# Paged sliding-window attention followed by token mixing and conditional low-rank layers

A Trainium2 kernel in raw Bass, and a series of changes to it. Each change is traced through the code, then its result is given.

The kernel first projects and stores new keys and values for 16 tiles of 128 tokens, two sequences per tile, and builds lookup tables for the conditional weights. A loop over 32 blocks then transposes gathered keys, forms scores in `sbk`, takes the softmax on the vector and scalar engines, transposes probabilities through `tb` and accumulates attention in `ob`. At odd blocks the tile before is mixed along its tokens and goes through a folded weight and low-rank factors, mostly in `gb`. In the query, output and folded-weight products each fp32 operand is split into a rounded f32r high half and a residue, so that three matmul products stand in for one. Every engine runs its own in-order queue, and counted semaphores order the uses of SBUF buffers and of the eight PSUM banks.

## The inputs

The reference program's inputs, by name, type and shape:

~~~text
x: float32 [32, 64, 512]
itok_Bx257_0_4111: int32 [32, 257]
itok_B_37_3939: int32 [32]
itok_B_0_7: int32 [32]
itok_B_0_3: int32 [32]
itok_B_0_6: int32 [32]
L0_cond_Wq: float32 [512, 512]
L0_cond_Wk: float32 [256, 512]
L0_cond_Wv: float32 [256, 512]
L0_cond_Wo: float32 [512, 512]
L0_cond_q_norm_scale: float32 [64]
L0_cond_k_norm_scale: float32 [64]
L0_cond_k_blocks: float32 [4112, 4, 16, 64]
L0_cond_v_blocks: float32 [4112, 4, 16, 64]
L1_cond_weights: float32 [8, 64, 64]
L2_cond_W_base: float32 [512, 512]
L2_cond_Wt: float32 [512, 512]
L2_cond_A: float32 [4, 16, 512]
L2_cond_B_w: float32 [4, 512, 16]
L2_cond_Wp: float32 [512, 512]
L2_cond_scaling: float32 [4]
L3_cond_W: float32 [512, 512]
L3_cond_A: float32 [8, 16, 512]
L3_cond_Bm: float32 [8, 512, 16]
L3_cond_scalings: float32 [8]
~~~

## The kernel

This version passes the check below. Parts that the changes do not touch are left out, as marked.

~~~python
import concourse.bass as bass
from concourse import mybir
from contextlib import ExitStack
import numpy as np
NB, NT, D = 32, 64, 512
G, HD = 4, 64
BLOCK, WINDOW, NSLOT = 16, 256, 257
NPOOL = 16 * NSLOT
TILES = NB // 2
C = D // 128
WS = 21
NW = 5
WX = WS + NW
WK = WS * BLOCK
CH = 3
KP = WK // CH
SP_ = KP // BLOCK
NE2, NE3, RANK = 4, 8, 16
STAGES = 3
WINDOWS = 5
NONE = 1 << 20
NEG = 1.0e30
SHIFT = 271
WIN_COLS = 32 * WS
TABLE_ROWS = NB * NSLOT + WS - WS + 4
_WIDTHS = [[("ident", 128), ("same_batch", 128), ("of3", NE3)],
           [("order", NW * NW * NB), ("off", 1), ("toff", NW * BLOCK), ("code", 1), ("ones", NB)],
           [("inv", 32), ("tpos", 1), ("win", 1)]]
CONST, NCONST = {}, [0, 0, 0]
# ... lines 30 to 33 left out
def constants():
    t = [np.zeros((rows, n), np.float32) for rows, n in zip((128, NB, 128), NCONST)]
    def put(name, a):
        k, c, w = CONST[name]
        t[k][:a.shape[0], c:c + w] = a.reshape(a.shape[0], w)
# ... lines 39 to 56 left out
    return t[0], t[1], t[2], masks
def after(eng, sem, value):
    if value > 0:
        eng.wait_ge(sem, value)
def build(nc, xt, xtok, kvrows, wkv, wq, wo, qs, ks, w1, wbn, wt, a2t, b2t, wpt, s2, w3, a3t, b3t, s3,
          table, kvl, subj, ad2, ad3, const, constf, conste, masks, out):
    f32, i32, f16, f32r = mybir.dt.float32, mybir.dt.int32, mybir.dt.float16, mybir.dt.float32r
    ALU, ACT, AX = mybir.AluOpType, mybir.ActivationFunctionType, mybir.AxisListType.X
    ctx = ExitStack()
    with ctx:
        def sb(name, shape, dt=f32):
            return ctx.enter_context(nc.sbuf_tensor(name, shape, dt))
        def sem(name):
            return ctx.enter_context(nc.semaphore(name))
        newkv = nc.dram_tensor("newkv", [NB * NT + 1, 2 * G * HD], f32).ap()
        newkv_t = newkv[1:NB * NT + 1, :].rearrange("(n p) f -> n p f", p=128)
        utab2 = nc.dram_tensor("utab2", [NE3 * NE2, RANK, 2, 512], f32).ap()
        utab3 = nc.dram_tensor("utab3", [NE3, RANK, 2, 512], f32).ap()
        ttab2 = nc.dram_tensor("ttab2", [NE2, 128, C, 2 * RANK], f32).ap()
        ttab3 = nc.dram_tensor("ttab3", [NE3, 128, C, 2 * RANK], f32).ap()
        wtab = nc.dram_tensor("wtab", [8, NT, NT], f32).ap()
        cst = [sb("cst", [128, NCONST[0]]), sb("cst_few", [NB, NCONST[1]]), sb("cst_first", [128, NCONST[2]])]
        def con(name, rows=128):
            k, c, w = CONST[name]
            return cst[k][0:rows, c:c + w]
# ... lines 82 to 91 left out
        def part(rows, words, dt=f32):
            v = windows[0:rows, at[0]:at[0] + words]
            at[0] += words
            return v if dt == f32 else v.bitcast(dt)
# ... lines 96 to 150 left out
        def early(name, shape, dt=f32):
            return early_ctx.enter_context(nc.sbuf_tensor(name, shape, dt))
# ... lines 153 to 166 left out
        xo = [sb(f"xo{i}", [128, 512]) for i in range(2)]
        zh, zl = sb("zh", [128, 128], f32r), sb("zl", [128, 128], f32r)
        zsum = sb("zsum", [128, 2 * C * 512 - 7 * 512 - 256])
        prob = [sb(f"prob{i}", [128, G, WK]) for i in range(3)]
        kt_s = [[sb(f"kt_s{i}{p}", [128, WK]) for p in range(2)] for i in range(2)]
        pt_s = [sb(f"pt_s{i}", [KP, CH, 128]) for i in range(G)]
        mask = [sb(f"mask{i}", [128, WK]) for i in range(3)]
        ot_s = [sb(f"ot_{w}", [128, 4, 128], f32r) for w in ("hi", "lo")]
        xtok_s = [stage[0], stage[2]]
        x2 = sb("x2", [128, 2, C, 128], f32r)
        x2_s = [x2[:, i] for i in range(2)]
        tsel = [sb(f"tsel{i}", [128, C, 4, 2 * RANK], f32r) for i in range(2)]
        u2p = [[x2[:, i].rearrange("p c t -> p (c t)") for i in range(2)],
               [ot_s[i][:].rearrange("p k t -> p (k t)") for i in range(2)],
               [tsel[i][:].rearrange("p c v r -> p (c v r)") for i in range(2)],
               [u2c[i].bitcast(f32r) for i in range(2)]]
        b3p = [prob[2][:].rearrange("p g k -> p (g k)")[:, 512 * i:512 * i + 512].bitcast(f32r) for i in range(2)]
        banks = ctx.enter_context(nc.psum_tensor("banks", [128, 8, 512], f32))
        bank = [banks[:, i] for i in range(8)]
        sbk = bank[0:4]
        tb = bank[4:6]
        ob = bank[6]
        gb = bank[7]
        names = """l_first l_const l_few l_kvc l_kv l_ad l_scale l_table l_wbn l_w3 l_low l_wt l_wpt l_low3 l_w1tab
            set_dve zeroed row0_stored slot_ready blk_ready blkd_ready blkrow_mm blkrow_ev covered same_ready later_ready
            lose_mm wcode_ready win_mm rows_ready idx_ready tab_ready scale_ready sin_done qtab_ready meta_ready w1_ident
            ka_mm k_sq k_vc k_ss k_ms k_rstd k_t2 k_n k_rot
            wb_ident w3_ident split_hi split_lo up_mm up_ev t2_mm t2_hi t2_ev t3_mm t3_hi t3_ev ct_mm ct_ev u2f_mm u2f_ev
            b3_scaled b3_hi b3_parts b3_stored comb_mm comb_ev u2_hi u2_parts wf_mm wf_hi wf_ev u_stored
            xq_hi xq_lo q_mm q_sq q_ss q_ms q_rstd q_t2 q_n q_rot qt_mm qt_ev
            kt_mm kt_ev s_mm negs_ready exp_done rinv_ready norm_done pt_mm pt_ev pv_mm ot_hi ot_lo
            wo_mm x1_ready l1_mm x2_hi x2_lo z_mm z_clear z_hi z_ready out_mm xo_ready""".split()
        S = {n: sem(n) for n in names}
        l_wkv = [sem(f"l_wkv{i}") for i in range(C)]
        l_stage = [sem(f"l_stage{i}") for i in range(STAGES)]
        l_xt = [sem(f"l_xt{i}") for i in range(4)]
        l_mask = [sem(f"l_mask{i}") for i in range(3)]
        l_w1 = [sem(f"l_w1{i}") for i in range(2)]
        l_tsel = [sem(f"l_tsel{i}") for i in range(2)]
        l_usel = [sem(f"l_usel{i}") for i in range(2)]
        l_xtok = [sem(f"l_xtok{i}") for i in range(2)]
        kv_stored = [sem(f"kv_stored{i}") for i in range(2)]
        stored = [sem(f"stored{i}") for i in range(2)]
        kv_in = [sem(f"kv_in{i}") for i in range(WINDOWS)]
        block = ctx.enter_context(nc.Block())
        splits = [(w[0][:, c], w[1][:, c], src[:, c]) for w, src in ((wq_s, wq), (wo_s, wo)) for c in range(C)]
        PAIRS = TILES // 2
        HW = WX * NB // 2
        HR = WIN_COLS // 2
        def x_count(t):
            return 1 if t == 0 else 4 + t // 4 + (1 if t % 4 else 0)
# ... lines 218 to 224 left out
        def qb(t):
            return gb if t == 0 else sbk[3]
        end = TILES - 1
        def end_attn(h):
            return ob[:].rearrange("p (u k t) -> p u k t", u=2, k=4)[:, :, 2 * h:2 * h + 2]
        def end_project(h):
            return (sbk[0], sbk[3])[h][:, 0:256]
        def end_out(h):
            return (sbk[2], ob)[h][:, 0:256]
        def end_tokens(o, h):
            return o[:, 2 * h:2 * h + 2].rearrange("p k (u t) -> p u k t", u=2)
        def end_mixed(h):
            return (sbk[1], tb[1])[h][:, 0:256].rearrange("p (c t) -> p c t", c=2)
        def kpair(i):
            return banks[:, 2 * (i % 3):2 * (i % 3) + 2]
        @block.sync
        def _(sp):
            sp.dma_start(wkv_s[:, 0], wkv[:, 0]).then_inc(l_wkv[0], 16)
            sp.dma_start(xt_s[0][:], xt[0]).then_inc(l_xt[0], 16)
            for c in range(1, C):
                sp.dma_start(wkv_s[:, c], wkv[:, c]).then_inc(l_wkv[c], 16)
# ... lines 246 to 249 left out
            def load_split(k):
                after(sp, S["split_lo"], k - STAGES + 1)
                sp.dma_start(stage[k % STAGES][:], splits[k][2]).then_inc(l_stage[k % STAGES], 16)
            def load_keys_x(i):
                for n in (2 * i + 4, 2 * i + 5):
                    sp.wait_ge(S["ka_mm"], n - 3)
                    if n == 4:
                        sp.wait_ge(S["xq_lo"], 1)
                    sp.dma_start(xt_s[n % 4][:], xt[n]).then_inc(l_xt[n % 4], 16)
            def store_pair(i):
                sp.wait_ge(S["k_rot"], i + 1)
                sp.wait_ge(S["k_vc"], i + 1)
                for a in range(2):
                    sp.dma_start(newkv_t[2 * i + a], kvo[i % 2][:, a]).then_inc(kv_stored[i % 2], 16)
            def load_rows(dst, src, name):
                for c in range(C):
                    sp.dma_start(dst[:, c], src[:, c]).then_inc(S[name], 16)
            def spread_rows():
                sp.wait_ge(S["rows_ready"], 1)
                for s in range(SP_):
                    sp.dma_start(idx_all[BLOCK * s:BLOCK * s + BLOCK].rearrange("p (k c) b -> p k c b", k=2),
                                 rows.rearrange("p k (c s b) -> p k c s b", c=CH, s=SP_)[:, :, :, s, :]).then_inc(S["idx_ready"], 16)
# ... lines 272 to 289 left out
            load_keys_x(5)
            sp.dma_start(a3_s[:], a3t).then_inc(S["l_low3"], 16)
            load_rows(wbn_s, wbn, "l_wbn")
            store_pair(5)
# ... lines 294 to 300 left out
            def load_x(t):
                if t < 4:
                    sp.wait_ge(S["ka_mm"], TILES)
                else:
                    sp.wait_ge(S["xq_lo"], t - 3)
                sp.dma_start(xt_s[t % 4][:], xt[t]).then_inc(l_xt[t % 4], 16)
            def load_mask(b):
                after(sp, S["negs_ready"], 4 * (b - 2))
                o = sp.value_load(offi[0:1, b:b + 1], min_val=0, max_val=SHIFT)
                sp.dma_start(mask[b % 3][:], masks[:, bass.ds(o, WK)]).then_inc(l_mask[b % 3], 16)
            def load_tile(t):
                i = t % 2
                after(sp, S["l1_mm"], t - 1)
                for u in range(2):
                    s = sp.value_load(subj_s[0:1, 2 * t + u:2 * t + u + 1], min_val=0, max_val=7)
                    h = slice(64 * u, 64 * u + 64)
                    sp.dma_start(w1i[i][h, h], wtab[bass.ds(s, 1)].rearrange("a c n -> (a c) n")).then_inc(l_w1[i], 16)
                after(sp, S["out_mm"], t - 1)
                if t == 0:
                    sp.wait_ge(S["wf_mm"], C)
                for u in range(2):
                    a2 = sp.value_load(ad2_s[0:1, 2 * t + u:2 * t + u + 1], min_val=0, max_val=NE2 - 1)
                    a3 = sp.value_load(ad3_s[0:1, 2 * t + u:2 * t + u + 1], min_val=0, max_val=NE3 - 1)
                    a23 = sp.value_load(pair_s[0:1, 2 * t + u:2 * t + u + 1], min_val=0, max_val=NE2 * NE3 - 1)
                    for l, tab, a in ((0, ttab2, a2), (1, ttab3, a3)):
                        sp.dma_start(tsel[i][:, :, 2 * u + l].bitcast(f32),
                                     tab[bass.ds(a, 1)].rearrange("a p c r -> (a p) c r")).then_inc(l_tsel[i], 16)
                    for l, tab, a in ((0, utab2, a23), (1, utab3, a3)):
                        sp.dma_start(usel[i][64 * u + 32 * l:64 * u + 32 * l + 32].bitcast(f32),
                                     tab[bass.ds(a, 1)].to_broadcast([2, RANK, 2, 512])).then_inc(l_usel[i], 16)
            sp.wait_ge(S["meta_ready"], 2)
            load_x(1)
            for i in range(2):
                sp.wait_ge(kv_stored[i], 32 * (PAIRS // 2))
            for b in range(3):
                load_mask(b)
            load_x(2)
            load_x(3)
            load_split(6)
            load_split(7)
            sp.wait_ge(S["w1_ident"], 1)
            sp.dma_start(wtab.rearrange("s c d -> c s d"), w1tab[:]).then_inc(S["u_stored"], 16)
            sp.wait_ge(S["t2_ev"], 1)
            sp.dma_start(ttab2.rearrange("e p c r -> p e (c r)"), t2tab[:].bitcast(f32).rearrange("p e c h r -> p e (c h r)")).then_inc(S["u_stored"], 16)
            sp.wait_ge(S["t3_ev"], 1)
            sp.dma_start(ttab3.rearrange("e p c r -> p e (c r)"), t3tab[:].bitcast(f32).rearrange("p e c h r -> p e (c h r)")).then_inc(S["u_stored"], 16)
            sp.wait_ge(S["b3_parts"], 1)
# ... lines 348 to 350 left out
            def store_tables():
                for j in range(NE3 // 2):
                    sp.wait_ge(S["u2_parts"], j + 1)
                    for v in range(2):
                        sp.dma_start(utab2[8 * j:8 * j + 8, :, v], u2p[j][v].bitcast(f32)).then_inc(S["u_stored"], 16)
                sp.wait_ge(S["u_stored"], 16 * 11)
                sp.wait_ge(S["b3_stored"], 32)
            def load_tokens(t):
                after(sp, S["x1_ready"], t - 1)
                sp.dma_start(xtok_s[t % 2][:], xtok[t]).then_inc(l_xtok[t % 2], 16)
            load_tokens(0)
            for k in range(NB):
                t = k // 2
                if k >= 1 and k + 2 < NB:
                    load_mask(k + 2)
                if k == 1:
                    store_tables()
                    load_tile(0)
                if k % 2 == 0:
                    if k:
                        load_tile(t)
# ... lines 372 to 381 left out
        def _(pool):
            P = nc.gpsimd
            P.memset(half[:], -0.5)
            P.memset(qt_s[1][:], 0.0)
            for i in range(2):
                P.memset(w1i[i][:], 0.0)
            P.memset(psum_p[0][:], 0.0).then_inc(S["zeroed"], 1)
            pool.wait_ge(S["zeroed"], 1)
            P.dma_start(newkv[0:1, :], qt_s[1][127:128]).then_inc(S["row0_stored"], 16)
            pool.wait_ge(S["slot_ready"], 1)
            for i in range(2):
                P.indirect_dma_start(blk_i[i][:], None, table, bass.IndirectOffsetOnAxis(ap=slots[:, i:i + 1], axis=0),
                                     bounds_check=NB * NSLOT + 3, oob_is_err=False).then_inc(S["l_table"], 16)
            pool.wait_ge(S["l_table"], 32)
            P.tensor_copy(blk[:, 0:WS], blk_i[0][:])
            P.tensor_copy(blk[:, WS:WX], blk_i[1][:, 0:NW]).then_inc(S["blk_ready"], 1)
            pool.wait_ge(S["blk_ready"], 1)
            pool.wait_ge(S["l_const"], 16)
            P.tensor_tensor(blkd.rearrange("p (s b) -> p s b", b=NB), blk[:].unsqueeze(2).to_broadcast([NB, WX, NB]),
                            con("ident", NB)[:, 0:NB].unsqueeze(1).to_broadcast([NB, WX, NB]), ALU.mult).then_inc(S["blkd_ready"], 1)
            def root(w, value, i):
                pool.wait_ge(S[w + "_ms"], value)
                P.tensor_tensor(rstd[i][:], ms[:], half[:], ALU.pow).then_inc(S[w + "_rstd"], 1)
            def split_low(k):
                pool.wait_ge(S["split_hi"], k + 1)
                P.tensor_tensor(splits[k][1], stage[k % STAGES][:], splits[k][0].bitcast(f32), ALU.subtract).then_inc(S["split_lo"], 1)
# ... lines 408 to 413 left out
            root("k", 3, 0)
            pool.wait_ge(S["blkrow_ev"], 2)
            for j in range(NW - 2, NW):
                last = P.tensor_scalar(same[:, j, :], blkrow, blk[:, WS + j:WS + j + 1], None, ALU.is_equal)
            last.then_inc(S["same_ready"], 1)
            split_low(0)
            root("k", 4, 0)
# ... lines 421 to 440 left out
            gather(1, 0)
            pool.wait_ge(S["row0_stored"], 16)
            for i in range(2):
                pool.wait_ge(kv_stored[i], 32 * (PAIRS // 2))
# ... lines 445 to 449 left out
            def root_query(t):
                root("q", t + 1, 1)
# ... lines 452 to 465 left out
        def _(act):
            A = nc.scalar
# ... lines 468 to 472 left out
            def xq_high(t):
                act.wait_ge(l_xt[t % 4], 16 * x_count(t))
                after(act, S["q_mm"], t)
                A.activation(xq_s[0][:], xt_s[t % 4][:], ACT.Copy).then_inc(S["xq_hi"], 1)
            act.wait_ge(S["tab_ready"], 1)
            A.activation(sinx[:], rest[:], ACT.Sin)
# ... lines 479 to 481 left out
            def key_pair(i):
# ... lines 483 to 486 left out
                after(act, kv_stored[i % 2], 32 * (i // 2))
                A.activation(kvo[i % 2][:, :, 256:512], kpair(i)[:, :, 256:512], ACT.Copy).then_inc(S["k_vc"], 1)
            def split_high(k):
                act.wait_ge(l_stage[k % STAGES], 16 * (k // STAGES + 1))
                A.activation(splits[k][0], stage[k % STAGES][:], ACT.Copy).then_inc(S["split_hi"], 1)
            def evac(dst, src, ready, done, value=1):
                act.wait_ge(S[ready], value)
                A.activation(dst, src, ACT.Copy).then_inc(S[done], 1)
            key_pair(0)
            for d, s in ((subj_s, subj), (ad2_s, ad2), (ad3_s, ad3)):
# ... lines 497 to 513 left out
            after(act, S["k_ss"], 7)
            A.activation(sq[:], gb[:].rearrange("p (h d) -> p h d", h=8), ACT.Square).then_inc(S["q_sq"], 1)
            act.wait_ge(S["q_ss"], 1)
            key_pair(7)
# ... lines 518 to 522 left out
            def keys_ev(b):
                for p in range(2):
                    act.wait_ge(S["kt_mm"], 2 * b + p + 1)
                    after(act, S["s_mm"], 4 * (b - 2) + 2 * p + 2)
                    A.activation(kt_s[b % 2][p][:], sbk[p][:, 0:WK], ACT.Copy).then_inc(S["kt_ev"], 1)
            def exps(b, g):
                act.wait_ge(S["negs_ready"], 4 * b + g + 1)
                after(act, S["norm_done"], 4 * (b - 2) + g + 1)
                pr = prob[b % 3][:, g, :]
                A.activation(pr, pr, ACT.Exp, bias=negmax[:, g:g + 1], scale=-1.0,
                             accum_out=psum_p[b % 2][:, g:g + 1]).then_inc(S["exp_done"], 1)
            def probs_ev(b, g):
                act.wait_ge(S["pt_mm"], 4 * b + g + 1)
                after(act, S["pv_mm"], b)
                A.activation(pt_s[g][:], tb[g % 2][0:KP, 0:CH * 128].rearrange("p (c q) -> p c q", c=CH),
                             ACT.Copy).then_inc(S["pt_ev"], 1)
            def attn_high(t):
                act.wait_ge(S["pv_mm"], 2 * t + 2)
                after(act, S["wo_mm"], t)
                if t == 0:
                    act.wait_ge(S["u_stored"], 16 * 11)
                A.activation(ot_s[0][:].rearrange("p k (u t) -> p u k t", u=2), ob[:].rearrange("p (u k t) -> p u k t", u=2, k=4),
                             ACT.Copy).then_inc(S["ot_hi"], 1)
            def query_square(t):
                act.wait_ge(S["q_mm"], t + 1)
# ... lines 548 to 551 left out
            def queries_ev(t):
                act.wait_ge(S["qt_mm"], t + 1)
                after(act, S["s_mm"], 8 * (t - 1))
                A.activation(qt_s[t % 2][:], sbk[2][:], ACT.Copy).then_inc(S["qt_ev"], 1)
            def mixed_high(t):
                act.wait_ge(S["l1_mm"], t + 1)
                after(act, S["out_mm"], t)
                if t == 0:
                    act.wait_ge(S["u_stored"], 16 * 11)
                A.activation(x2_s[0], gb[:].rearrange("p (c t) -> p c t", c=C), ACT.Copy).then_inc(S["x2_hi"], 1)
            def out_ev(t):
                act.wait_ge(S["out_mm"], t + 1)
                after(act, stored[t % 2], 16 * (t // 2))
                A.activation(xo[t % 2][:], gb[:], ACT.Copy).then_inc(S["xo_ready"], 1)
            def store_out(t):
                act.wait_ge(S["xo_ready"], t + 1)
                act.dma_start(out[t], xo[t % 2][:]).then_inc(stored[t % 2], 16)
            def fold_high(k):
                act.wait_ge(S["wf_mm"], k + 1)
                A.activation(wf_s[0][:, k], (gb if k else ob)[:], ACT.Copy).then_inc(S["wf_hi"], 1)
            queries_ev(0)
            evac(t3tab[:, :, :, 0].rearrange("p e c r -> p c e r"), tb[1][:].rearrange("p (c e r) -> p c e r", c=C, e=NE3), "t3_mm", "t3_hi")
            evac(ct[:], tb[0][:, 0:64], "ct_mm", "ct_ev")
            keys_ev(0)
            act.wait_ge(S["u2f_mm"], 1)
            A.activation(u2f, gb[:], ACT.Copy, scale=s2_s[:]).then_inc(S["u2f_ev"], 1)
            for g in range(G):
                exps(0, g)
# ... lines 580 to 629 left out
            A.activation(ot_s[0][:].rearrange("p k (u t) -> p u k t", u=2), ob[:].rearrange("p (u k t) -> p u k t", u=2, k=4),
                         ACT.Copy).then_inc(S["ot_hi"], 1)
            out_ev(end - 1)
            store_out(end - 1)
            for h in range(2):
                act.wait_ge(S["l1_mm"], TILES + h)
                act.wait_ge(S["out_mm"], end)
                A.activation(x2_s[0][:, 2 * h:2 * h + 2], end_mixed(h), ACT.Copy).then_inc(S["x2_hi"], 1)
            for h in range(2):
                act.wait_ge(S["out_mm"], TILES + h)
                after(act, stored[1], 16 * (end // 2))
                A.activation(xo[1][:, 256 * h:256 * h + 256], end_out(h), ACT.Copy).then_inc(S["xo_ready"], 1)
        @block.vector
        def _(dve):
            V = nc.vector
            n_set = [0]
            def link(ins):
                n_set[0] += 1
                ins.then_inc(S["set_dve"], 1)
                dve.wait_ge(S["set_dve"], n_set[0])
            dve.wait_ge(S["l_kvc"], 16)
            link(V.tensor_scalar(kvc[:, 1:2], kvc[:, 0:1], 4, None, ALU.arith_shift_right))
# ... lines 652 to 656 left out
            link(V.tensor_tensor(kvcf[:, 4:5], kvcf[:, 0:1], con("win", NB), ALU.add))
            V.tensor_copy(slots[:], kvcf[:, 3:5]).then_inc(S["slot_ready"], 1)
            link(V.scalar_tensor_tensor(kvcf[:, 5:6], kvcf[:, 0:1], -16.0, kvcf[:, 1:2], ALU.mult, ALU.add))
            dve.wait_ge(S["l_kv"], 16)
# ... lines 661 to 668 left out
            MAGIC = 1.5 * 2.0 ** 23
# ... lines 670 to 683 left out
            link(V.scalar_tensor_tensor(cover[:], wt_tok[:], float(NT), wt_ge[:], ALU.is_lt, ALU.mult))
            V.scalar_tensor_tensor(code[:], wt_tok[:], con("code", NB), cover[:], ALU.add, ALU.mult).then_inc(S["covered"], 1)
            dve.wait_ge(S["l_scale"], 32)
            V.tensor_scalar(nscale["q"][:], nscale["q"][:], 1.0, None, ALU.add)
# ... lines 688 to 716 left out
            def index_first():
                dve.wait_ge(S["blkrow_ev"], 2)
                for j in range(NW - 2):
                    last = V.tensor_scalar(same[:, j, :], blkrow, blk[:, WS + j:WS + j + 1], None, ALU.is_equal)
                link(last)
            def index_later():
                dve.wait_ge(S["same_ready"], 1)
                V.tensor_tensor(later, same[:, :, WIN_COLS:], con("order", NB).rearrange("p (j e) -> p j e", j=NW),
                                ALU.mult).then_inc(S["later_ready"], 1)
            def index_code():
                dve.wait_ge(S["lose_mm"], 1)
                V.scalar_tensor_tensor(wcode[:], bank[6][0:NB, 0:NW * BLOCK], 0.0, code[:], ALU.is_equal, ALU.mult).then_inc(S["wcode_ready"], 1)
            def index_rows():
                dve.wait_ge(S["win_mm"], 1)
# ... lines 731 to 740 left out
            def meta():
                link(V.tensor_scalar(w0f[:], k0f[:], -16.0, 0.0, ALU.add, ALU.max))
                link(V.scalar_tensor_tensor(w0f[:], w0f[:], 16.0, kvf[:], ALU.mult, ALU.subtract))
                V.tensor_scalar(offi[:], w0f[:], float(SHIFT), None, ALU.add).then_inc(S["meta_ready"], 1)
                dve.wait_ge(S["l_ad"], 16 * 5)
                V.tensor_copy(adf[:, 0, :], ad2_s[:])
                link(V.tensor_copy(adf[:, 1, :], ad3_s[:]))
                link(V.scalar_tensor_tensor(adf[:, 2, :], adf[:, 1, :], float(NE2), adf[:, 0, :], ALU.mult, ALU.add))
                V.tensor_copy(pair_s[:], adf[:, 2, :]).then_inc(S["meta_ready"], 1)
                dve.wait_ge(S["l_w1tab"], 16)
                V.tensor_tensor(w1tab[:], w1tab[:], con("ident", NT)[:, 0:NT].unsqueeze(1).to_broadcast([NT, 8, 64]), ALU.add).then_inc(S["w1_ident"], 1)
# ... lines 752 to 762 left out
            key_pair(6)
            def low(hi, dst, src, ready, value, done):
                dve.wait_ge(S[ready], value)
                V.tensor_tensor(dst, src, hi.bitcast(f32), ALU.subtract).then_inc(S[done], 1)
            def split_low(k):
                dve.wait_ge(S["split_lo"], k)
                low(splits[k][0], splits[k][1], stage[k % STAGES][:], "split_hi", k + 1, "split_lo")
            def query_first(t):
                dve.wait_ge(S["q_sq"], t + 1)
                dve.wait_ge(S["k_rot"], min(7 + t, PAIRS))
                after(dve, S["q_rot"], t)
                src = qb(t)[:].rearrange("p (h d) -> p h d", h=8)
                cos, sin = (x["q"][:, t:t + 1, :] for x in (costab, sintab))
                V.tensor_tensor(t1[:], src, cos.to_broadcast([128, 8, 64]), ALU.mult)
                V.tensor_tensor(t2[:, :, 0:32], src[:, :, 32:64], sin[:, :, 0:32].to_broadcast([128, 8, 32]), ALU.mult)
                V.tensor_tensor(t2[:, :, 32:64], src[:, :, 0:32], sin[:, :, 32:64].to_broadcast([128, 8, 32]), ALU.mult).then_inc(S["q_t2"], 1)
            def query_sums(t):
                V.reduce_sum(ss[:], sq[:], AX).then_inc(S["q_ss"], 1)
                dve.wait_ge(S["q_ss"], t + 1)
                V.tensor_scalar(ms[:], ss[:], 1.0 / HD, 1e-6, ALU.mult, ALU.add).then_inc(S["q_ms"], 1)
                dve.wait_ge(S["q_t2"], t + 1)
                V.tensor_tensor(t1[:], t1[:], t2[:], ALU.add).then_inc(S["q_n"], 1)
# ... lines 785 to 805 left out
            def b3_split():
                dve.wait_ge(S["b3_scaled"], 1)
                V.tensor_copy(b3p[0], b3_s[:]).then_inc(S["b3_hi"], 1)
                dve.wait_ge(S["b3_hi"], 1)
                V.tensor_tensor(b3p[1], b3_s[:], b3p[0].bitcast(f32), ALU.subtract).then_inc(S["b3_parts"], 1)
            def combined_low(j):
                if j == 3:
                    dve.wait_ge(S["u2_parts"], 2)
                low(u2p[j][0], u2p[j][1], u2c[j], "u2_hi", j + 1, "u2_parts")
            def xq_low(t):
                low(xq_s[0][:], xq_s[1][:], xt_s[t % 4][:], "xq_hi", t + 1, "xq_lo")
# ... lines 817 to 823 left out
            xq_low(1)
            low(t3tab[:, :, :, 0].rearrange("p e c r -> p c e r"), t3tab[:, :, :, 1].rearrange("p e c r -> p c e r"),
                tb[1][:].rearrange("p (c e r) -> p c e r", c=C, e=NE3), "t3_hi", 1, "t3_ev")
            dve.wait_ge(S["ct_ev"], 1)
            V.tensor_tensor(ctm, ct[:].unsqueeze(1).to_broadcast([128, NE3, 64]),
                            con("of3").unsqueeze(2).to_broadcast([128, NE3, 64]), ALU.mult).then_inc(S["ct_ev"], 1)
            def soft(b, g):
                dve.wait_ge(l_mask[b % 3], 16 * (b // 3 + 1))
                if b == 2 and g == 0:
                    dve.wait_ge(S["b3_stored"], 32)
                dve.wait_ge(S["s_mm"], 4 * b + g + 1)
                after(dve, S["exp_done"], 4 * (b - 1) + g + 1)
                after(dve, S["pt_mm"], 4 * (b - 3) + g + 1)
                V.tensor_tensor_reduce(out=prob[b % 3][:, g, :], in0=sbk[g][:, 0:WK], in1=mask[b % 3][:],
                                       scale=-1.0 / 16, scalar=3.0e38, op0=ALU.add, op1=ALU.min,
                                       accum_out=negmax[:, g:g + 1]).then_inc(S["negs_ready"], 1)
            def scale(b, p):
                dve.wait_ge(S["exp_done"], 4 * b + 2 * p + 2)
                V.reciprocal(rinv[b % 2][:, 2 * p:2 * p + 2], psum_p[b % 2][:, 2 * p:2 * p + 2]).then_inc(S["rinv_ready"], 1)
                dve.wait_ge(S["rinv_ready"], 2 * b + p + 1)
                for g in (2 * p, 2 * p + 1):
                    pr = prob[b % 3][:, g, :]
                    V.tensor_scalar(pr, pr, rinv[b % 2][:, g:g + 1], None, ALU.mult).then_inc(S["norm_done"], 1)
            def attn_low(t):
                low(ot_s[0][:].rearrange("p k (u t) -> p u k t", u=2), ot_s[1][:].rearrange("p k (u t) -> p u k t", u=2),
                    ob[:].rearrange("p (u k t) -> p u k t", u=2, k=4), "ot_hi", t + 1, "ot_lo")
            def residual(t):
                dve.wait_ge(S["wo_mm"], t + 1)
                dve.wait_ge(l_xtok[t % 2], 16 * (t // 2 + 1))
                V.tensor_tensor(x1[:], gb[:], xtok_s[t % 2][:], ALU.add).then_inc(S["x1_ready"], 1)
            def mixed_low(t):
                low(x2_s[0], x2_s[1], gb[:].rearrange("p (c t) -> p c t", c=C), "x2_hi", t + 1, "x2_lo")
            def ranks(t):
                dve.wait_ge(S["z_mm"], t + 1)
                z = sbk[3][0:64, 0:256].rearrange("p (u a t) -> p u a t", u=2, a=2)
                own = [slice(64 * u, 64 * u + 64) for u in range(2)]
                if t >= 1:
                    dve.wait_ge(S["out_mm"], t)
                for u in range(2):
                    V.tensor_copy(zh[own[u], own[u]], z[:, u, 0])
                    last = V.reduce_sum(zsum[own[u], 0:64], z[:, u].rearrange("p a t -> p t a"), AX)
                last.then_inc(S["z_hi"], 1)
                dve.wait_ge(S["z_hi"], t + 1)
                for u in range(2):
                    last = V.tensor_tensor(zl[own[u], own[u]], zsum[own[u], 0:64], zh[own[u], own[u]].bitcast(f32), ALU.subtract)
                last.then_inc(S["z_ready"], 1)
# ... lines 870 to 876 left out
            def fold_low(k):
                low(wf_s[0][:, k], wf_s[1][:, k], (gb if k else ob)[:], "wf_hi", k + 1, "wf_ev")
            def combine(j):
                dve.wait_ge(S["comb_mm"], j + 1)
                dve.wait_ge(S["u2f_ev"], 1)
                V.scalar_tensor_tensor(u2c[j], tb[j % 2][:], s2_s[:], u2f, ALU.mult, ALU.add).then_inc(S["comb_ev"], 1)
            b3_split()
            for g in range(G):
                soft(0, g)
            combine(0)
            combine(1)
            scale(0, 0)
            scale(0, 1)
# ... lines 890 to 898 left out
            for k in range(NB):
# ... lines 900 to 903 left out
                    mixed_low(t - 1)
                if k >= 1:
                    scale(k, 1)
                if k % 2 == 0:
                    if t >= 1:
                        attn_low(t - 1)
                    if t + 1 < TILES:
                        query_first(t + 1)
                        query_sums(t + 1)
                    if t >= 1:
                        residual(t - 1)
                    if k == 0:
                        fold_low(1)
# ... lines 917 to 920 left out
                else:
                    if t == 0:
                        fold_low(2)
                        fold_low(3)
                    if t + 2 < TILES:
                        xq_low(t + 2)
                    if t >= 1:
                        ranks(t - 1)
                    if n < NB:
                        for g in range(G):
                            soft(n, g)
                    if k == 1:
                        ranks_clear()
            for h in range(2):
                low(end_tokens(ot_s[0], h), end_tokens(ot_s[1], h), end_attn(h), "ot_hi", TILES, "ot_lo")
            for h in range(2):
                dve.wait_ge(S["wo_mm"], TILES + h)
                dve.wait_ge(l_xtok[end % 2], 16 * (end // 2 + 1))
                cols = slice(256 * h, 256 * h + 256)
                V.tensor_tensor(x1[:, cols], end_project(h), xtok_s[end % 2][:, cols], ALU.add).then_inc(S["x1_ready"], 1)
            for h in range(2):
                low(x2_s[0][:, 2 * h:2 * h + 2], x2_s[1][:, 2 * h:2 * h + 2], end_mixed(h), "x2_hi", TILES + h, "x2_lo")
            ranks(end)
        @block.tensor
        def _(pe):
            mm = nc.tensor.matmul
            def dense(to, lhs, rhs):
                for c in range(C):
                    last = mm(to, lhs(c), rhs(c), start=(c == 0), stop=(c == C - 1))
                return last
            def dense3(to, lhs, rhs, more=False):
                for c in range(C):
                    for a, b in ((0, 0), (0, 1), (1, 0)):
                        last = mm(to, lhs(a, c), rhs(b, c), start=(c == 0 and a == b), stop=(c == C - 1 and a == 1 and not more))
                return last
# ... lines 956 to 967 left out
            def queries(t):
                pe.wait_ge(S["xq_lo"], t + 1)
                after(pe, S["negs_ready"], 8 * t - 4)
                dense3(qb(t)[:], lambda p, c: xq_s[p][:, c, :], lambda p, c: wq_s[p][:, c, :]).then_inc(S["q_mm"], 1)
# ... lines 972 to 978 left out
            def index_blocks():
                pe.wait_ge(S["blkd_ready"], 1)
                pe.wait_ge(S["l_few"], 16)
                for i in range(2):
                    last = mm(bank[6 + i][0:NB, 0:HW], con("ones", NB), blkd[:, HW * i:HW * i + HW], start=True, stop=True)
                last.then_inc(S["blkrow_mm"], 1)
            def index_lose():
                pe.wait_ge(S["later_ready"], 1)
                pe.wait_ge(S["covered"], 1)
                for j in range(NW):
                    for k in range(NW):
# ... lines 990 to 1013 left out
            for n in range(14, TILES):
                key_tile(n)
            def turned(to, w, r, n):
                for k in range(C):
                    last = dense(to[:, n * k:n * k + n], lambda c: w[:, c, 128 * k:128 * k + 128], lambda c: r[:, c, :])
                return last
# ... lines 1020 to 1022 left out
            pe.wait_ge(S["k_vc"], PAIRS - 2)
            turned(bank[4], wpt_s, b2_s, 64).then_inc(S["up_mm"], 1)
            pe.wait_ge(S["l_wt"], 16 * C)
            turned(bank[5], wt_s, a2_s, 64).then_inc(S["t2_mm"], 1)
            pe.wait_ge(S["l_const"], 16)
            pe.wait_ge(S["k_t2"], PAIRS)
            pe.wait_ge(S["k_vc"], PAIRS)
            queries_t(0)
            pe.wait_ge(S["up_ev"], 1)
            pe.wait_ge(S["l_low3"], 32)
            dense(bank[4][:, 0:64], lambda c: a3_s[:, c, :], lambda c: upt[:, c, 0, :]).then_inc(S["ct_mm"], 1)
            pe.wait_ge(S["wb_ident"], 1)
            pe.wait_ge(S["t2_ev"], 1)
            turned(bank[5], wbn_s, a3_s, 128).then_inc(S["t3_mm"], 1)
            pe.wait_ge(S["w3_ident"], 1)
            dense(gb[:], lambda c: upt[:, c].rearrange("p e r -> p (e r)"), lambda c: w3_s[:, c, :]).then_inc(S["u2f_mm"], 1)
            def combined(j):
                pe.wait_ge(S["ct_ev"], 2)
                pe.wait_ge(S["b3_scaled"], 1)
                pe.wait_ge(S["t3_ev"], 1)
                after(pe, S["comb_ev"], j - 1)
                mm(tb[j % 2][:], ctm[:, 2 * j:2 * j + 2, :], b3_s[:], start=True, stop=True).then_inc(S["comb_mm"], 1)
            def fold(k):
                after(pe, S["wf_ev"], k)
                if k == 1:
                    pe.wait_ge(S["u2f_ev"], 1)
                dense((gb if k else ob)[:], lambda c: wbn_s[:, c, 128 * k:128 * k + 128], lambda c: w3_s[:, c, :]).then_inc(S["wf_mm"], 1)
            def keys_t(b):
                pe.wait_ge(kv_in[b % WINDOWS], 96 * (b // WINDOWS + 1))
                after(pe, S["negs_ready"], 4 * b)
                for p in range(2):
                    for c in range(CH):
                        last = nc.tensor.transpose(sbk[p][:, KP * c:KP * c + KP], kv_s[b % WINDOWS][:, c, 128 * p:128 * p + 128],
                                                   ident[0:KP, 0:KP])
                    last.then_inc(S["kt_mm"], 1)
            def scores(b):
# ... lines 1059 to 1065 left out
                for g in range(G):
# ... lines 1067 to 1070 left out
                    cols = slice(256 * p + 128 * u, 256 * p + 128 * u + 128)
                    mm(sbk[g][:, 0:WK], qt_s[t % 2][r, cols], kt_s[b % 2][p][r, :], start=True, stop=True).then_inc(S["s_mm"], 1)
            def probs_t(b, g):
                pe.wait_ge(S["norm_done"], 4 * b + g + 1)
                after(pe, S["pt_ev"], 4 * b + g - 1)
                for c in range(CH):
                    last = nc.tensor.transpose(tb[g % 2][0:KP, 128 * c:128 * c + 128], prob[b % 3][:, g, KP * c:KP * c + KP], ident)
                last.then_inc(S["pt_mm"], 1)
            def values(b):
                t, u = b // 2, b % 2
                after(pe, S["ot_lo"], t)
                for p in range(2):
                    pe.wait_ge(S["pt_ev"], 4 * b + 2 * p + 2)
                    for c in range(CH):
                        for h in range(2):
                            g = 2 * p + h
                            col = 256 * u + 128 * p
                            last = mm(ob[64 * h:64 * h + 64, col:col + 128], kv_s[b % WINDOWS][:, c, 256 + 64 * g:320 + 64 * g],
                                      pt_s[g][:, c, :], start=(c == 0), stop=(c == CH - 1))
                last.then_inc(S["pv_mm"], 1)
            def project(t):
                pe.wait_ge(S["ot_lo"], t + 1)
                if t == 0:
                    pe.wait_ge(S["wf_ev"], C)
                after(pe, S["xo_ready"], t)
                dense3(gb[:], lambda p, c: ot_s[p][:, c, :], lambda p, c: wo_s[p][:, c, :]).then_inc(S["wo_mm"], 1)
            def mix(t):
                pe.wait_ge(S["x1_ready"], t + 1)
                pe.wait_ge(l_w1[t % 2], 32 * (t // 2 + 1))
                for c in range(C):
                    last = mm(gb[:, 128 * c:128 * c + 128], x1[:, 128 * c:128 * c + 128], w1i[t % 2][:], start=True, stop=True)
                last.then_inc(S["l1_mm"], 1)
            def base(t):
                pe.wait_ge(S["x2_lo"], t + 1)
                dense3(gb[:], lambda p, c: x2_s[p][:, c, :], lambda p, c: wf_s[p][:, c, :], more=True)
            def ranks(t, b):
                pe.wait_ge(l_tsel[t % 2], 64 * (t // 2 + 1))
                pe.wait_ge(S["x2_lo"], t + 1)
                pe.wait_ge(S["negs_ready"], 4 * b + 4)
                for u in range(2):
                    for c in range(C):
                        last = mm(sbk[3][0:64, 128 * u:128 * u + 128].rearrange("p (a t) -> p a t", a=2),
                                  tsel[t % 2][:, c, 2 * u:2 * u + 2].rearrange("p v r -> p (v r)"), x2[:, :, c, 64 * u:64 * u + 64],
                                  start=(c == 0), stop=(c == C - 1))
                last.then_inc(S["z_mm"], 1)
# ... lines 1116 to 1130 left out
            for k in range(NB):
# ... lines 1132 to 1144 left out
                    scores(n)
                    if k == 0:
                        pe.wait_ge(S["wf_ev"], 1)
                    values(k)
                else:
                    if t >= 1:
                        mix(t - 1)
                    else:
                        fold(2)
                    if t + 1 < TILES:
                        queries_t(t + 1)
                    if n < NB:
                        keys_t(n)
                    probs_t(k, 0)
                    probs_t(k, 1)
                    if t >= 1:
                        base(t - 1)
                        ranks(t - 1, k)
                    else:
                        fold(3)
                    probs_t(k, 2)
# ... lines 1166 to 1171 left out
            def project_end():
                pe.wait_ge(S["negs_ready"], 4 * NB)
                for h in range(2):
                    cols = slice(256 * h, 256 * h + 256)
# ... lines 1176 to 1188 left out
            def base_end(h):
                pe.wait_ge(S["x2_lo"], TILES + h)
                for v in range(2):
                    for c in (2 * h, 2 * h + 1):
# ... lines 1193 to 1204 left out
            base_end(0)
            pe.wait_ge(S["x2_lo"], TILES + 1)
            ranks(end, NB - 1)
            base_end(1)
            up_end()
def kernel(x, itok_Bx257_0_4111, itok_B_37_3939, itok_B_0_7, itok_B_0_3, itok_B_0_6,
# ... lines 1211 to 1215 left out
    def chunks(a):
        a = np.asarray(a)
        return np.ascontiguousarray(a.reshape(-1, 128, a.shape[1]).transpose(1, 0, 2))
# ... lines 1219 to 1225 left out
    arrays = dict(
# ... lines 1227 to 1239 left out
        s2=np.tile(np.repeat(np.asarray(L2_cond_scaling), RANK), 2)[:, None],
# ... lines 1241 to 1252 left out
    args = {n: nc.dram_tensor(n + "_dram", a.shape, mybir.dt.from_np(a.dtype), kind="ExternalInput").ap()
            for n, a in arrays.items()}
    out = nc.dram_tensor("out_dram", (TILES, 128, D), mybir.dt.float32, kind="ExternalOutput").ap()
# ... lines 1256 to 1259 left out
~~~

## The check

Each version is built for the chip and then run in the instruction-level simulator with its race detector on. The run must end, and the outputs must be finite and agree with the reference within bounds. A version can fail by a data race (a PSUM bank conflict among them), a semaphore race, a deadlock, NaN or inf, wrong values, a read of memory that it has not written, or a refusal by the build. The simulator fills memory that was never written with NaN and refuses most reads of bytes that still belong to an earlier tile.

## Change 1, to the kernel above

This one passes the check and is taken as given; some later changes start from it.

~~~diff
--- before.py
+++ after.py
@@ -235,6 +235,10 @@
             return o[:, 2 * h:2 * h + 2].rearrange("p k (u t) -> p u k t", u=2)
         def end_mixed(h):
             return (sbk[1], tb[1])[h][:, 0:256].rearrange("p (c t) -> p c t", c=2)
+        def mixed():
+            return banks[:, 5:8:2, 0:256].rearrange("p u (c t) -> p u c t", c=C)
+        def by_sequence(x):
+            return x.rearrange("p c (u t) -> p u c t", u=2)
         def kpair(i):
             return banks[:, 2 * (i % 3):2 * (i % 3) + 2]
         @block.sync
@@ -852,7 +856,7 @@
                 dve.wait_ge(l_xtok[t % 2], 16 * (t // 2 + 1))
                 V.tensor_tensor(x1[:], gb[:], xtok_s[t % 2][:], ALU.add).then_inc(S["x1_ready"], 1)
             def mixed_low(t):
-                low(x2_s[0], x2_s[1], gb[:].rearrange("p (c t) -> p c t", c=C), "x2_hi", t + 1, "x2_lo")
+                low(by_sequence(x2_s[0]), by_sequence(x2_s[1]), mixed(), "x2_hi", t + 1, "x2_lo")
             def ranks(t):
                 dve.wait_ge(S["z_mm"], t + 1)
                 z = sbk[3][0:64, 0:256].rearrange("p (u a t) -> p u a t", u=2, a=2)
@@ -1098,7 +1102,9 @@
                 pe.wait_ge(S["x1_ready"], t + 1)
                 pe.wait_ge(l_w1[t % 2], 32 * (t // 2 + 1))
                 for c in range(C):
-                    last = mm(gb[:, 128 * c:128 * c + 128], x1[:, 128 * c:128 * c + 128], w1i[t % 2][:], start=True, stop=True)
+                    for u in range(2):
+                        own = slice(64 * u, 64 * u + 64)
+                        last = mm(mixed()[:, u, c], x1[own, 128 * c:128 * c + 128], w1i[t % 2][own, own], start=True, stop=True)
                 last.then_inc(S["l1_mm"], 1)
             def base(t):
                 pe.wait_ge(S["x2_lo"], t + 1)
@@ -1156,6 +1162,7 @@
                     if n < NB:
                         keys_t(n)
                     probs_t(k, 0)
+                    after(pe, S["x2_lo"], t)
                     probs_t(k, 1)
                     if t >= 1:
                         base(t - 1)
~~~

## Change 2, on top of change 1

~~~diff
--- before.py
+++ after.py
@@ -182,7 +182,7 @@
                [u2c[i].bitcast(f32r) for i in range(2)]]
         b3p = [prob[2][:].rearrange("p g k -> p (g k)")[:, 512 * i:512 * i + 512].bitcast(f32r) for i in range(2)]
         banks = ctx.enter_context(nc.psum_tensor("banks", [128, 8, 512], f32))
-        bank = [banks[:, i] for i in range(8)]
+        bank = [banks[:, i] for i in (0, 1, 5, 6, 2, 3, 4, 7)]
         sbk = bank[0:4]
         tb = bank[4:6]
         ob = bank[6]
@@ -236,11 +236,12 @@
         def end_mixed(h):
             return (sbk[1], tb[1])[h][:, 0:256].rearrange("p (c t) -> p c t", c=2)
         def mixed():
-            return banks[:, 5:8:2, 0:256].rearrange("p u (c t) -> p u c t", c=C)
+            return banks[:, 6:8, 0:256].rearrange("p u (c t) -> p u c t", c=C)
         def by_sequence(x):
             return x.rearrange("p c (u t) -> p u c t", u=2)
         def kpair(i):
-            return banks[:, 2 * (i % 3):2 * (i % 3) + 2]
+            first = (0, 5, 2)[i % 3]
+            return banks[:, first:first + 2]
         @block.sync
         def _(sp):
             sp.dma_start(wkv_s[:, 0], wkv[:, 0]).then_inc(l_wkv[0], 16)
@@ -562,7 +563,7 @@
                 after(act, S["out_mm"], t)
                 if t == 0:
                     act.wait_ge(S["u_stored"], 16 * 11)
-                A.activation(x2_s[0], gb[:].rearrange("p (c t) -> p c t", c=C), ACT.Copy).then_inc(S["x2_hi"], 1)
+                A.activation(by_sequence(x2_s[0]), mixed(), ACT.Copy).then_inc(S["x2_hi"], 1)
             def out_ev(t):
                 act.wait_ge(S["out_mm"], t + 1)
                 after(act, stored[t % 2], 16 * (t // 2))
@@ -1098,7 +1099,8 @@
                     pe.wait_ge(S["wf_ev"], C)
                 after(pe, S["xo_ready"], t)
                 dense3(gb[:], lambda p, c: ot_s[p][:, c, :], lambda p, c: wo_s[p][:, c, :]).then_inc(S["wo_mm"], 1)
-            def mix(t):
+            def mix(t, b):
+                pe.wait_ge(S["negs_ready"], 4 * b + 4)
                 pe.wait_ge(S["x1_ready"], t + 1)
                 pe.wait_ge(l_w1[t % 2], 32 * (t // 2 + 1))
                 for c in range(C):
@@ -1154,7 +1156,7 @@
                     values(k)
                 else:
                     if t >= 1:
-                        mix(t - 1)
+                        mix(t - 1, k)
                     else:
                         fold(2)
                     if t + 1 < TILES:
@@ -1162,7 +1164,6 @@
                     if n < NB:
                         keys_t(n)
                     probs_t(k, 0)
-                    after(pe, S["x2_lo"], t)
                     probs_t(k, 1)
                     if t >= 1:
                         base(t - 1)
~~~

The change reorders the PSUM banks so that mixed() covers sbk[3] and gb, makes mixed_high read mixed(), and replaces the x2_lo wait before probs_t(k, 1) with a negs_ready wait in mix. Two things are to be checked: whether nothing else writes sbk[3] between mix and the end of mixed_low, and whether kpair and every use of bank name the same banks after the reordering.

At odd k the PE has issued `scores(k)`, whose g = 3 product lies in `sbk[3]`, before `mix(t - 1, k)`. Its reader `soft(k, 3)` posts `negs_ready` number 4k + 4, the count that `mix` awaits. Afterwards `keys_t(n)` writes `sbk[0]` and `sbk[1]`, `probs_t` writes `tb`, `queries_ev` takes the query transposes from `sbk[2]`, and `base` and `ranks` wait for `x2_lo` t. Banks 6 and 7 thus stand until `mixed_low` is done. The new wait closes no circle: the vector engine issues `soft(k, 3)` ahead of `mixed_low(t - 1)`, because `scale(k, 1)`, directly behind it, needs `exp_done` 4k + 4. Of ACT, `soft(k, 3)` awaits only `exp_done` 4k, which `values(k - 1)` has already needed, through `pt_ev` 4k, before `mix`.

The list maps `bank[0]` to `bank[7]` onto 0, 1, 5, 6, 2, 3, 4, 7. `kpair` starts at 0, 5 and 2, so its pairs are `bank[0:2]`, `bank[2:4]` and `bank[4:6]`, the entries that starts 0, 2 and 4 named. `index_blocks` uses `bank[6]` and `bank[7]`, now 4 and 7, which lie in no pair. The sharing of banks is unchanged, and `tb[1]` is outside `mixed()`.

Verdict: it passes the check.

Result: the version passed the check.

## Change 3, on top of change 2

~~~diff
--- before.py
+++ after.py
@@ -563,7 +563,7 @@
                 after(act, S["out_mm"], t)
                 if t == 0:
                     act.wait_ge(S["u_stored"], 16 * 11)
-                A.activation(by_sequence(x2_s[0]), mixed(), ACT.Copy).then_inc(S["x2_hi"], 1)
+                A.activation(x2_s[0], gb[:].rearrange("p (c t) -> p c t", c=C), ACT.Copy).then_inc(S["x2_hi"], 1)
             def out_ev(t):
                 act.wait_ge(S["out_mm"], t + 1)
                 after(act, stored[t % 2], 16 * (t // 2))
~~~

The change makes mixed_high fill x2_s[0] from the whole of gb, while mix still writes, and mixed_low still reads, mixed(). Two things are to be checked: whether x2_s[0] and x2_s[1] together still carry the mixed tile closely enough for base and ranks, and whether every column of gb that mixed_high reads holds finite, settled data at that moment.

`mix` puts sequence 0 in `sbk[3]` and sequence 1 in columns 0 to 255 of `gb`. `mixed_high` stores all of `gb`, rounded, in `x2_s[0]`, so that half is no longer near the mixed tile. `mixed_low` stores `mixed()` minus `x2_s[0]` element by element, so, up to the f32r rounding of that difference, the halves add up to the mixed tile for a finite `x2_s[0]` whose scale is that of the tile. In `base`, `dense3` leaves out only `x2_s[1]` times `wf_s[1]`, and `wf_s[1]` is what rounding left of the weights. The PE's `ranks` streams both halves, and the vector engine's `ranks` adds them in `zsum` before it forms `zl`. The error has the size of one f32r rounding.

Columns 256 to 511 of `gb` come from `project`, which writes `gb[:]` before `x1_ready` lets `mix` start; `residual` adds the same columns into `x1`, so their scale is that of the tile. The Trainium skill's page "PSUM — Partial Sum Buffer" says a first matmul clears bits and leaves unwritten data readable. `mixed_high` waits for `l1_mm`, and `base` rewrites `gb` only after `x2_lo`, so every column is finite and settled.

Verdict: it passes the check.

Result: the version passed the check.

## Change 4, on top of change 2

~~~diff
--- before.py
+++ after.py
@@ -182,7 +182,7 @@
                [u2c[i].bitcast(f32r) for i in range(2)]]
         b3p = [prob[2][:].rearrange("p g k -> p (g k)")[:, 512 * i:512 * i + 512].bitcast(f32r) for i in range(2)]
         banks = ctx.enter_context(nc.psum_tensor("banks", [128, 8, 512], f32))
-        bank = [banks[:, i] for i in (0, 1, 5, 6, 2, 3, 4, 7)]
+        bank = [banks[:, i] for i in range(8)]
         sbk = bank[0:4]
         tb = bank[4:6]
         ob = bank[6]
~~~

The change puts the bank list back in plain order, while mixed() stays on banks 6 and 7 and kpair keeps its starts 0, 5 and 2. Two things are to be checked: whether the bank 6 columns that mix writes hold nothing of values(k - 1) or values(k) still to be read, and whether each kpair covers only banks whose earlier readers have been waited for.

In plain order `ob` is bank 6, and bank 6 is also the first half of `mixed()`. `values(k - 1)` with k odd has u = 0 and fills columns 0 to 255 of `ob`; `mix(t - 1, k)` then writes those 256 columns. `attn_high(t)` reads `ob` only at `pv_mm` 2t + 2, after `values(k)`, so sequence 0's attention is destroyed. That fault lies in the block loop, and the key phase comes before it.

`kpair(1)` covers banks 5 and 6, and ACT's `key_pair` reads it on 128 partitions. `index_blocks` writes `bank[6 + i][0:NB, 0:HW]`, which for i = 0 is 416 columns of bank 6 on partitions 0 to 31. It belongs to the same phase, since Pool's `root("k", 4, 0)` stands behind `blkrow_ev` 2. Its waits are `blkd_ready`, from Pool, and `l_few`, from a load; neither reports ACT's reads.

In the version it starts from, `bank[6]` was bank 4, outside every pair, and needed no such order. Now a PE write and an ACT read share a bank and quadrant unordered. The Trainium skill's page "PSUM — Partial Sum Buffer" calls this an unarbitrated collision.

Verdict: it fails with a data race.

Result: the version failed with a data race.

~~~text
PsumBankConflict: PSUM bank conflict (core 0): Activation READ(banks) and the earlier PE WRITE(banks) both use PSUM bank 6, partitions 0-31, and nothing orders them: the earlier instruction is PE instruction #25 and engine Activation is only synchronized with PE instructions through #16. Two engines may not access one 2048-byte PSUM bank within the same 32-partition quadrant at the same time, reads included and whether or not their bytes overlap (here partitions 0-31 on PE and 0-127 on Activation): the bank is one single-ported RAM per partition and the hardware does not arbitrate. On trn2 the NEFF runs to completion and NRT reports TRAINIUM_NC_ERROR_TYPE_PSUM_COLLISION (NRT_EXEC_COMPLETED_WITH_ERR, code 1004), a colliding read can return corrupted data and a colliding Activation or DVE write is mostly dropped; measured for every pairing of a PE write, an Activation read or write and a DVE read or write in one block, clean across quadrants and across banks. Order the two with a semaphore wait, or put them on different banks. (neuron-cc's scheduler fences such pairs, in a pass concourse does not run; Tile serializes the accesses to each PSUM bank.)
[cut]
~~~

## Change 5, on top of change 1

~~~diff
--- before.py
+++ after.py
@@ -562,7 +562,7 @@
                 after(act, S["out_mm"], t)
                 if t == 0:
                     act.wait_ge(S["u_stored"], 16 * 11)
-                A.activation(x2_s[0], gb[:].rearrange("p (c t) -> p c t", c=C), ACT.Copy).then_inc(S["x2_hi"], 1)
+                A.activation(by_sequence(x2_s[0]), mixed(), ACT.Copy).then_inc(S["x2_hi"], 1)
             def out_ev(t):
                 act.wait_ge(S["out_mm"], t + 1)
                 after(act, stored[t % 2], 16 * (t // 2))
@@ -1162,7 +1162,6 @@
                     if n < NB:
                         keys_t(n)
                     probs_t(k, 0)
-                    after(pe, S["x2_lo"], t)
                     probs_t(k, 1)
                     if t >= 1:
                         base(t - 1)
~~~

The change makes mixed_high read mixed() in the by_sequence order and removes the x2_lo wait that stood before probs_t(k, 1). Two things are to be checked: whether the remaining waits keep probs_t(k, 1) from writing tb[1] before mixed_high and mixed_low have read it, and whether mixed_high and mixed_low cover the same elements of x2_s[0] and mixed().

`mixed()` is bank 5, which is `tb[1]`, and bank 7. `mixed_high` now reads both and posts `x2_hi`; `mixed_low` waits for that, reads both and posts `x2_lo`. The first odd k with a tile to mix is 3. After `mix(0)`, `probs_t(3, 1)` waits for `norm_done` 14 and `pt_ev` 12. `values(2)` had already waited for `pt_ev` 12 before `mix(0)`. `norm_done` 14 comes from `scale(3, 0)`, which precedes `mixed_low(0)`: `scale(3, 1)`, directly behind `mixed_low(0)`, needs `rinv_ready` 8 and so an earlier `scale(3, 0)`. The `x2_lo` wait in `base(0)` stands behind the transposes.

No printed wait thus keeps the transposes into `tb[1]` from starting while `mixed_high(0)` reads bank 5. `mixed_low(0)` is exposed too, but `x2_hi` puts ACT's read first. The Trainium skill's page "PSUM — Partial Sum Buffer" states that two engines in one bank and quadrant collide without arbitration.

At the second place, `by_sequence(x2_s[0])` and `mixed()` are both ordered u, c, t with sizes 2, 4 and 64, and both functions use them. The pairing is right, but the race on bank 5 remains.

Verdict: it fails with a data race.

Result: the version failed with a data race.

~~~text
PsumBankConflict: PSUM bank conflict (core 0): PE WRITE(banks) and the earlier Activation READ(banks) both use PSUM bank 5, partitions 0-31, and nothing orders them: the earlier instruction is Activation instruction #99 and engine PE is only synchronized with Activation instructions through #96. Two engines may not access one 2048-byte PSUM bank within the same 32-partition quadrant at the same time, reads included and whether or not their bytes overlap (here partitions 0-127 on Activation and 0-111 on PE): the bank is one single-ported RAM per partition and the hardware does not arbitrate. On trn2 the NEFF runs to completion and NRT reports TRAINIUM_NC_ERROR_TYPE_PSUM_COLLISION (NRT_EXEC_COMPLETED_WITH_ERR, code 1004), a colliding read can return corrupted data and a colliding Activation or DVE write is mostly dropped; measured for every pairing of a PE write, an Activation read or write and a DVE read or write in one block, clean across quadrants and across banks. Order the two with a semaphore wait, or put them on different banks. (neuron-cc's scheduler fences such pairs, in a pass concourse does not run; Tile serializes the accesses to each PSUM bank.)
[cut]
~~~
